# Vector-engine order in the adjacency load phase: first evidence check, first-layer h1 read, and input layer-norm blocks

A Trainium2 kernel in raw Bass, reviewed for correctness before it was run.

## The reference

~~~python
import numpy as np
import jax
import jax.numpy as jnp
def _softmax(x, axis=-1):
    return jax.nn.softmax(x, axis=axis)
def _gelu(x):
    return jax.nn.gelu(x, approximate=True)
def _silu(x):
    return jax.nn.silu(x)
def _sigmoid(x):
    return jax.nn.sigmoid(x)
def _layernorm(x, axis=-1, eps=1e-05):
    m = jnp.mean(x, axis=axis, keepdims=True)
    v = jnp.var(x, axis=axis, keepdims=True)
    return (x - m) / jnp.sqrt(v + eps)
def _scatter_add(tgt, idx, src, axis=0):
    return tgt.at[idx].add(src)
def _segment_sum(src, seg, n):
    return jax.ops.segment_sum(src, seg, n)
kernel_name = 'mk_adj_preln_d1_adj_r2_b7f4cd'
def setup_inputs(seed: int=0):
    np.random.seed(seed)
    _w = jnp.asarray
    def _rec_inputs():
        import jax
        import jax.numpy as jnp
        _gk = jax.random.key(seed)
        x = -0.0005207 + 1.001 * jax.random.normal(jax.random.fold_in(_gk, 1), (4096, 128), jnp.float32)
        _a = jax.random.bernoulli(jax.random.fold_in(_gk, 2), 0.00195312, (4096, 4096))
        _a = jnp.logical_or(_a, jnp.swapaxes(_a, -1, -2))
        _a = jnp.logical_or(_a, jnp.eye(4096, dtype=bool))
        _af = _a.astype(jnp.float32)
        adj = _af
        return (x, adj)
    x, adj = _rec_inputs()
    def _L0_gnn_setup():
        import jax, jax.numpy as jnp
        import numpy as np
        N = 4096
        EMB = 128
        EDGE_P = 0.004
        LN_EPS = 1e-05
        def _layernorm(h, g, b):
            mu = jnp.mean(h, axis=-1, keepdims=True)
            var = jnp.mean(jnp.square(h - mu), axis=-1, keepdims=True)
            return (h - mu) * jax.lax.rsqrt(var + LN_EPS) * g + b
        key = jax.random.key(seed)
        ks = jax.random.split(key, 10)
        x = jax.random.normal(ks[0], (N, EMB), dtype=jnp.float32)
        adj = (jax.random.uniform(ks[1], (N, N)) < EDGE_P).astype(jnp.float32)
        adj = jnp.fill_diagonal(adj, 1.0, inplace=False)
        s = 1.0 / np.sqrt(EMB)
        W1 = jax.random.normal(ks[2], (EMB, EMB), dtype=jnp.float32) * s
        b1 = jax.random.normal(ks[3], (EMB,), dtype=jnp.float32) * s
        W2 = jax.random.normal(ks[4], (EMB, EMB), dtype=jnp.float32) * s
        b2 = jax.random.normal(ks[5], (EMB,), dtype=jnp.float32) * s
        W3 = jax.random.normal(ks[6], (EMB, EMB), dtype=jnp.float32) * s
        b3 = jax.random.normal(ks[7], (EMB,), dtype=jnp.float32) * s
        ones = jnp.ones((EMB,), jnp.float32)
        zeros = jnp.zeros((EMB,), jnp.float32)
        return {'x': x, 'adj': adj, 'W1': W1, 'b1': b1, 'W2': W2, 'b2': b2, 'W3': W3, 'b3': b3, 'g1': ones, 'be1': zeros, 'g2': ones, 'be2': zeros, 'g3': ones, 'be3': zeros}
    _L0_gnn_all = _L0_gnn_setup()
    _L0_gnn_in = {k: v for k, v in _L0_gnn_all.items() if k in ('W1', 'b1', 'W2', 'b2', 'W3', 'b3', 'g1', 'be1', 'g2', 'be2', 'g3', 'be3')}
    del _L0_gnn_all
    return {'x': x, 'adj': adj, 'L0_gnn_W1': _L0_gnn_in['W1'], 'L0_gnn_b1': _L0_gnn_in['b1'], 'L0_gnn_W2': _L0_gnn_in['W2'], 'L0_gnn_b2': _L0_gnn_in['b2'], 'L0_gnn_W3': _L0_gnn_in['W3'], 'L0_gnn_b3': _L0_gnn_in['b3'], 'L0_gnn_g1': _L0_gnn_in['g1'], 'L0_gnn_be1': _L0_gnn_in['be1'], 'L0_gnn_g2': _L0_gnn_in['g2'], 'L0_gnn_be2': _L0_gnn_in['be2'], 'L0_gnn_g3': _L0_gnn_in['g3'], 'L0_gnn_be3': _L0_gnn_in['be3']}
def reference(x, adj, L0_gnn_W1, L0_gnn_b1, L0_gnn_W2, L0_gnn_b2, L0_gnn_W3, L0_gnn_b3, L0_gnn_g1, L0_gnn_be1, L0_gnn_g2, L0_gnn_be2, L0_gnn_g3, L0_gnn_be3):
    import jax
    import jax.numpy as jnp
    def _L0_gnn_ref(x, adj, W1, b1, W2, b2, W3, b3, g1, be1, g2, be2, g3, be3):
        import jax, jax.numpy as jnp
        import numpy as np
        N = 4096
        EMB = 128
        EDGE_P = 0.004
        LN_EPS = 1e-05
        def _layernorm(h, g, b):
            mu = jnp.mean(h, axis=-1, keepdims=True)
            var = jnp.mean(jnp.square(h - mu), axis=-1, keepdims=True)
            return (h - mu) * jax.lax.rsqrt(var + LN_EPS) * g + b
        dinv = jnp.sum(adj, axis=-1) ** (-0.5)
        A = adj * dinv[:, None] * dinv[None, :]
        h1 = x @ W1 + b1
        n1 = _layernorm(jax.nn.relu(A @ h1) + h1, g1, be1)
        h2 = n1 @ W2 + b2
        n2 = _layernorm(jax.nn.relu(A @ h2) + n1, g2, be2)
        h3 = n2 @ W3 + b3
        n3 = _layernorm(jax.nn.relu(A @ h3) + n2, g3, be3)
        return n3
    h = jnp.maximum(_layernorm(x, axis=-1), 0.0)
    x = x + _L0_gnn_ref(h, adj, L0_gnn_W1, L0_gnn_b1, L0_gnn_W2, L0_gnn_b2, L0_gnn_W3, L0_gnn_b3, L0_gnn_g1, L0_gnn_be1, L0_gnn_g2, L0_gnn_be2, L0_gnn_g3, L0_gnn_be3)
    return x
_drawn_inputs = setup_inputs
def setup_inputs(seed=0):
    import zlib
    import numpy as np
    out = dict(_drawn_inputs(seed))
    spreads = {'L0_gnn_g1': (1.0, 0.2),
     'L0_gnn_be1': (0.0, 0.1),
     'L0_gnn_g2': (1.0, 0.2),
     'L0_gnn_be2': (0.0, 0.1),
     'L0_gnn_g3': (1.0, 0.2),
     'L0_gnn_be3': (0.0, 0.1)}
    factors = {}
    for name, (base, spread) in spreads.items():
        noise = np.random.default_rng([zlib.crc32(name.encode()), seed]).standard_normal(out[name].shape)
        drawn = base * np.exp(spread * noise) if base else spread * noise
        out[name] = jnp.asarray(drawn.astype(out[name].dtype))
    for name, factor in factors.items():
        out[name] = (out[name] * factor).astype(out[name].dtype)
    return out
~~~

## The kernel before

This version passed the check below.

Parts that the change does not touch are left out, as marked.

~~~python
from contextlib import ExitStack
import concourse.bass as bass
from concourse import mybir
FP32 = mybir.dt.float32
FP16 = mybir.dt.float16
FP8 = mybir.dt.float8e4
I32 = mybir.dt.int32
ALU = mybir.AluOpType
ACT = mybir.ActivationFunctionType
AX = mybir.AxisListType
P = 128
N = 4096
E = 128
T = N // P
CW = 512
NC = N // CW
TC = CW // P
LAYERS = 3
EPS = 1e-5
HS_SCALE = 4096.0
ACT_SHARE = ("act", "dve", "act", "dve", "act")
UNIT = 2048
SLOTS = 4
UPPER = [(k, c, min(UNIT, N - c)) for k in range(T) for c in range(k * P, N, UNIT)]
UPPER_OF = [[u for u, (kk, _, _) in enumerate(UPPER) if kk == k] for k in range(T)]
LUNIT = 512
LSLOTS = 5
LOWER = [(k, c, min(LUNIT, k * P - c)) for k in range(T) for c in range(0, k * P, LUNIT)]
PARTS = 16
NA = 5
XPARTS = 4
SPARE = NC - NA
AHEAD = 5
USES, USES_OF, LAST_MIRROR = [("xT", 0, 0, "act"), ("h1", 0, 0, "dve")], [], [None] * T
_left = [(k, j) for k in range(T) for j in range(0, k, TC)]
_mirrors = 0
for _k in range(T):
# ... lines 38 to 43 left out
    for _to, _j in list(_left):
        if _to == _k or (len(USES) - _first < AHEAD and _to < T - 5 and _j + TC <= min(_k, _to)):
            _left.remove((_to, _j))
            LAST_MIRROR[_to] = len(USES)
# ... lines 48 to 50 left out
BEHIND = 3
AT_ONCE = 2
SCALED = 1
def reads(engine, use):
    return sum(u[3] == engine for u in USES[:use + 1])
ITEMS = [(l, c, c * TC, TC) for l in range(LAYERS) for c in range(NC)]
_l, _c, _t, _n = ITEMS.pop()
ITEMS += [(_l, _c, _t, _n // 2), (_l, _c - 2, _t + _n // 2, _n // 2)]
LAST = 2 * NC
PACE, G_LAG, N_LAG, H_LAG, VERIFY = 12, 14, 29, 33, 2
WIDE = 4
FIRST_AT = [0] * NA + [(q - NA + 1) * T for q in range(NA, NC)]
FIRST_AT += [(NC - NA + max(WIDE, q - NC + 1)) * T for q in range(NC, LAST)]
FIRST_AT += [FIRST_AT[-1] + max(2, q - LAST + 1) * T for q in range(LAST, len(ITEMS))]
BACK_AT = []
# ... lines 66 to 68 left out
SUM_AT = BACK_AT[-2] + 18
EV_UPPER = 0
EV_LOWER = EV_UPPER + len(UPPER)
EV_DIAG = EV_LOWER + len(LOWER)
EV_LO = EV_DIAG + NC
EV_END = EV_LO + LAYERS * T
_NORM = ["y", "stats", "moments", "variance", "rstd", "centred"]
_NEXT = ["n_transposed", "nT_copied", "projected", "h", "h_kept", "h_scaled", "hs_stored"]
_LAYER = ["row_transposed", "rowT_copied", "summed", "dinv_fetched", "residual_fetched", "scaled"]
STEPS = ([["row_summed", "dinv_found", "dinv_kept"] + _NORM + ["n"] + _NEXT]
         + [_LAYER + _NORM + ["gained", "n"] + _NEXT] * (LAYERS - 1)
         + [_LAYER + _NORM + ["gained", "n", "result"]])
def tile_begins(stage, i):
# ... lines 82 to 84 left out
def general_sync(nc, sp, m):
    for stage in range(LAYERS + 1):
        with sp.Fori(0, T) as i:
            sp.wait_ge(m.step, tile_begins(stage, i))
            sp.dma_start(m.row[:, :], m.adj[bass.ts(i, P), :]).then_inc(m.row_in, 16)
            if stage in (0, LAYERS):
                sp.dma_start(m.xt[:, :], m.x[bass.ts(i, P), :]).then_inc(m.x_in, 16)
            if stage == LAYERS:
                sp.wait_ge(m.step, after(stage, i, "result"))
                sp.dma_start(m.out[bass.ts(i, P), :], m.result[:, :]).then_inc(m.stored, 16)
    sp.wait_ge(m.stored, 16 * T)
def general_tensor(nc, pe, m):
    for stage in range(LAYERS + 1):
        with pe.Fori(0, T) as i:
            if stage:
# ... lines 100 to 108 left out
                last.then_inc(m.step, 1)
            if stage < LAYERS:
                pe.wait_ge(m.step, after(stage, i, "n"))
                nc.tensor.transpose(m.bank[1][:, 0:P], m.n[:, :], m.ident[:, :]).then_inc(m.step, 1)
# ... lines 113 to 115 left out
def general_scalar(nc, act, m):
    for stage in range(LAYERS + 1):
        with act.Fori(0, T) as i:
            if stage:
# ... lines 120 to 122 left out
                last.then_inc(m.step, 1)
            if stage < LAYERS:
                act.wait_ge(m.step, after(stage, i, "n_transposed"))
                nc.scalar.activation(m.nT[:, :], m.bank[1][:, 0:P], ACT.Copy).then_inc(m.step, 1)
def general_pool(nc, pool, m):
    for stage in range(LAYERS + 1):
        with pool.Fori(0, T) as i:
            if stage == 0:
# ... lines 131 to 136 left out
def general_vector(nc, dve, m):
    def carry():
        nc.vector.memset(m.carrier[:, :], 0.0)
    nc.vector.memset(m.eps[:, :], EPS).then_inc(m.step, 1)
    for stage in range(LAYERS + 1):
        with dve.Fori(0, T) as i:
            def then(ins, step):
# ... lines 144 to 172 left out
            else:
                then(nc.vector.tensor_scalar(m.n[:, :], m.y[:, :], 0.0, None, ALU.max), "n")
            if stage < LAYERS:
                dve.wait_ge(m.step, after(stage, i, "projected"))
                then(nc.vector.tensor_tensor(m.h[:, :], m.bank[2][:, 0:E], m.b[:, stage, :], ALU.add), "h")
# ... lines 178 to 186 left out
def build(nc, x, adj, w, b, g, be, out):
# ... lines 188 to 191 left out
    with ctx:
        def sb(name, shape, dt):
            return ctx.enter_context(nc.sbuf_tensor(name, shape, dt))
        def sem(name):
            return ctx.enter_context(nc.semaphore(name))
# ... lines 197 to 201 left out
        ident8 = sb("ident8", [P, P], FP8)
        w_sb = sb("w_sb", [P, LAYERS, E], FP32)
        b_bc = sb("b_bc", [P, LAYERS, E], FP32)
        g_bc = sb("g_bc", [P, LAYERS, E], FP32)
        be_bc = sb("be_bc", [P, LAYERS, E], FP32)
        evidence = sb("evidence", [P, EV_END], FP32)
        rs_part = sb("rs_part", [P, T, PARTS], FP32)
# ... lines 209 to 245 left out
        bank = [ctx.enter_context(nc.psum_tensor(f"bank{i}", [P, CW], FP32)) for i in range(NC)]
        def tiles(ap):
            return ap.rearrange("p (t e) -> p t e", e=E)
        x_in = [sem(f"x_in{i}") for i in range(XPARTS)]
        params_in = sem("params_in")
        x_again = sem("x_again")
        slot_in = [sem(f"slot_in{i}") for i in range(SLOTS)]
# ... lines 253 to 350 left out
        def _(pool):
# ... lines 352 to 370 left out
            for k in range(T):
                if k % TC == 0 and k // TC + 1 < NC:
                    rstd_of_x(k // TC + 1)
                pool.wait_ge(converted, UPPER_OF[k][-1] + 1)
# ... lines 375 to 389 left out
                l, _, t0, nt = ITEMS[q]
                pool.wait_ge(zg_ok, q + 1)
                nc.gpsimd.tensor_tensor(nres[:, t0:t0 + nt, :], tiles(yb[:, q % 2, :])[:, 0:nt, :],
                                        be_bc[:, l:l + 1, :].to_broadcast([P, nt, E]), ALU.add).then_inc(n_ok, 1)
            for q in range(len(ITEMS)):
                l, _, _, nt = ITEMS[q]
                if q == LAST:
                    pool.wait_ge(acc_done, LAST)
                    pool.dma_start(xb, x_v).then_inc(x_again, 16)
                    pool.wait_ge(x_again, 16)
                    nc.gpsimd.tensor_tensor(xb, xb, be_bc[:, LAYERS - 1:LAYERS, :].to_broadcast([P, T, E]),
                                            ALU.add).then_inc(xb_ok, 1)
                pool.wait_ge(mv_ok, q + 1)
                if q >= 2:
                    pool.wait_ge(z_ok, q - 1)
                chain(nc.gpsimd.tensor_scalar(vare[:, q % 2, 0:nt], mv[:, q % 2, 0:nt, 1], EPS, None, ALU.add))
                last = nc.gpsimd.tensor_tensor(rstd[:, q % 2, 0:nt], vare[:, q % 2, 0:nt], mhalf[:, 0:nt], ALU.pow)
                if q < LAST:
                    chain(last)
                    pool.wait_ge(nmean_ok, q + 1)
                    last = nc.gpsimd.tensor_tensor(nmr[:, q % 2, :], nmean[:, q % 2, :], rstd[:, q % 2, :], ALU.mult)
                last.then_inc(rstd_ok, 1)
                if q < LAST:
                    shift(q)
            with unless_clean(pool):
                general_pool(nc, pool, m)
        @block.scalar
        def _(act):
            tx = T // XPARTS
            for i in range(XPARTS):
                act.dma_start(x_sb[:, i * tx:(i + 1) * tx, :], x_v[:, i * tx:(i + 1) * tx, :]).then_inc(x_in[i], 16)
                if i == 0:
                    for l in range(LAYERS):
                        act.dma_start(w_sb[:, l, :], w[l]).then_inc(params_in, 16)
                        act.dma_start(b_bc[:, l, :], b[l].partition_broadcast(P)).then_inc(params_in, 16)
                        act.dma_start(g_bc[:, l, :], g[l].partition_broadcast(P)).then_inc(params_in, 16)
                        act.dma_start(be_bc[:, l, :], be[l].partition_broadcast(P)).then_inc(params_in, 16)
            def convert(u):
                k, c0, width = UPPER[u]
                act.wait_ge(slot_in[u % SLOTS], 16 * (u // SLOTS + 1))
                nc.scalar.activation(adj8[:, k, c0:c0 + width], stage[:, u % SLOTS, 0:width], ACT.Copy,
                                     accum_out=rs_part[:, k, u - UPPER_OF[k][0]:u - UPPER_OF[k][0] + 1],
                                     saturate=False).then_inc(converted, 1)
            def read_spare(use, k):
                kind, i, n, engine = USES[use]
                if engine != "act":
                    return
                act.wait_ge(spare_filled, use + 1)
                src = bank[NA + use % SPARE]
                if kind == "xT":
                    if i >= 2:
                        act.wait_ge(h1_ok, i - 1)
                    nc.scalar.activation(xT[:, i % 2, :], src[:, :], ACT.Copy).then_inc(read_by["act"], 1)
                else:
                    k, i = i
                    nc.scalar.activation(adj8[:, k, i * P:(i + n) * P], src[:, 0:n * P], ACT.Copy,
                                         accum_out=rs_part[:, k, 2 + i // TC:3 + i // TC],
                                         saturate=False).then_inc(read_by["act"], 1)
            def high_1(k):
                act.wait_ge(dinv_ok, k + 1)
                act.wait_ge(h1_ok, k // TC + 1)
                nc.scalar.activation(hs_a[:, k, 0, :], nres[:, k, :], ACT.Copy,
                                     scale=dinv_in[:, k:k + 1]).then_inc(hi1_ok, 1)
            act.wait_ge(parts_zero, 1)
            read_spare(0, 0)
            for k in range(T):
                if k == T - 5:
                    act.wait_ge(h1_ok, NC)
                uses, units = USES_OF[k], UPPER_OF[k]
                half = (len(uses) + 1) // 2
                convert(units[0])
                for use in uses[:half]:
                    read_spare(use, k)
                if k >= SCALED:
                    high_1(k - SCALED)
                for u in units[1:]:
                    convert(u)
                for use in uses[half:]:
                    read_spare(use, k)
            for k in range(T - SCALED, T):
                high_1(k)
            def relu_out(q):
                _, bk, _, nt = ITEMS[q]
                act.wait_ge(acc_done, q + 1)
                if q == 0:
                    act.wait_ge(checked, len(UPPER))
                if q >= 2:
                    act.wait_ge(back_ps, q - 1)
                nc.scalar.activation(reluT[:, q % 2, 0:nt * P], bank[bk][:, 0:nt * P], ACT.Relu).then_inc(relu_ok, 1)
            def standardise(q):
                act.wait_ge(rstd_ok, q + 1)
                y = tiles(yb[:, q % 2, :])
                for t in range(TC):
                    last = nc.scalar.activation(y[:, t, :], y[:, t, :], ACT.Identity, bias=nmr[:, q % 2, t:t + 1],
                                                scale=rstd[:, q % 2, t:t + 1])
                last.then_inc(z_ok, 1)
            def copy_nT(q):
                act.wait_ge(nT_ps, q + 1)
                if q:
                    act.wait_ge(h_ps, q)
                nc.scalar.activation(nT[:, 0, :], bank[ITEMS[q][1]][:, :], ACT.Copy).then_inc(nT_ok, 1)
            def high(q):
                l, _, t0, nt = ITEMS[q]
                act.wait_ge(h_ok, q + 1)
                for t in range(nt):
                    k = t0 + t
                    last = nc.scalar.activation(hs_of[l + 1][:, k, 0, :], tiles(hb[:, 0, :])[:, t, :], ACT.Copy,
                                                scale=dinv_in[:, k:k + 1])
                last.then_inc(hi_ok, 1)
            order = []
            for q in range(LAST):
                order.append((max(FIRST_AT[q], BACK_AT[q] - 10), relu_out, q))
                order.append((BACK_AT[q] + 12, standardise, q))
                order.append((BACK_AT[q] + N_LAG, copy_nT, q))
                order.append((BACK_AT[q] + H_LAG + 2, high, q))
            for _, step, q in sorted(order, key=lambda entry: entry[0]):
                step(q)
            for q in range(LAST, len(ITEMS)):
                relu_out(q)
            with unless_clean(act):
                general_scalar(nc, act, m)
        @block.vector
        def _(dve):
            def check(u):
                _, _, width = UPPER[u]
                dve.wait_ge(slot_in[u % SLOTS], 16 * (u // SLOTS + 1))
                if u >= 2:
                    dve.wait_ge(checked, u - 1)
                src = stage[:, u % SLOTS, 0:width]
                nc.vector.scalar_tensor_tensor(out=junk[:, u % 2, 0:width], in0=src, scalar=1.0, in1=src,
                                               op0=ALU.is_equal, op1=ALU.not_equal,
                                               accum_out=evidence[:, EV_UPPER + u:EV_UPPER + u + 1],
                                               saturate=False).then_inc(checked, 1)
            def verify(v):
                k, c0, width = LOWER[v]
                dve.wait_ge(lslot_in[v % LSLOTS], 16 * (v // LSLOTS + 1))
                src = lslot[v % LSLOTS][:, 0:width]
                nc.vector.scalar_tensor_tensor(out=src, in0=src, scalar=1.0, in1=adj8[:, k, c0:c0 + width],
                                               op0=ALU.mult, op1=ALU.not_equal,
                                               accum_out=evidence[:, EV_LOWER + v:EV_LOWER + v + 1]
                                               ).then_inc(verified, 1)
            def verify_diagonal(d):
                dve.wait_ge(diag_ps, d + 1)
                if d:
                    dve.wait_ge(diag_ok, d)
                first = d * TC * (T + 1)
                own = adj8[:, :, :].rearrange("p t (s n) -> p (t s) n", n=P)[:, first:first + (TC - 1) * (T + 1) + 1:T + 1, :]
                nc.vector.scalar_tensor_tensor(out=diag_out, in0=tiles(bank[NC - 2 + d % 2][:, :]), scalar=1.0, in1=own,
                                               op0=ALU.mult, op1=ALU.not_equal,
                                               accum_out=evidence[:, EV_DIAG + d:EV_DIAG + d + 1],
                                               saturate=False).then_inc(diag_ok, 1)
            def norm_x(i):
                if i % (NC // XPARTS) == 0:
                    dve.wait_ge(x_in[i // (NC // XPARTS)], 16)
                for t in range(TC):
                    last = nc.vector.bn_stats(st0[:, t, :], x_sb[:, i * TC + t, :])
                last.then_inc(stat0, 1)
                dve.wait_ge(stat0, i + 1)
                if i:
                    dve.wait_ge(rstd0_ok, i)
                for t in range(TC):
                    last = nc.vector.bn_aggr(mv0[:, t, :], st0[:, t, :])
                last.then_inc(mv0_ok, 1)
                dve.wait_ge(mv0_ok, i + 1)
                for t in range(TC):
                    xt = x_sb[:, i * TC + t, :]
                    last = nc.vector.tensor_scalar(xt, xt, mv0[:, t, 0:1], 0.0, ALU.subtract, ALU.max)
                last.then_inc(relu0_ok, 1)
            def h_1(i, src):
                dve.wait_ge(rstd0_ok, i + 1)
                for t in range(TC):
                    k = i * TC + t
                    last = nc.vector.scalar_tensor_tensor(out=nres[:, k, :], in0=tiles(src)[:, t, :],
                                                          scalar=rstd0[:, k:k + 1], in1=b_bc[:, 0, :],
                                                          op0=ALU.mult, op1=ALU.add)
                last.then_inc(h1_ok, 1)
            def read_spare(use, k):
                kind, i, n, engine = USES[use]
                if engine != "dve":
                    return
                dve.wait_ge(spare_filled, use + 1)
                src = bank[NA + use % SPARE]
                if kind == "h1":
                    h_1(i, src[:, :])
                    dve.wait_ge(h1_ok, i + 1)
                    nc.vector.memset(tick[:, :], 0.0).then_inc(read_by["dve"], 1)
                else:
                    k, i = i
                    nc.vector.tensor_scalar(adj8[:, k, i * P:(i + n) * P], src[:, 0:n * P], 0.0, 0.0, ALU.add, ALU.add,
                                            accum_out=rs_part[:, k, 2 + i // TC:3 + i // TC],
                                            saturate=False).then_inc(read_by["dve"], 1)
            def low_1(k):
                dve.wait_ge(hi1_ok, k + 1)
                nc.vector.scalar_tensor_tensor(out=hs_a[:, k, 1, :], in0=nres[:, k, :], scalar=dinv_in[:, k:k + 1],
                                               in1=hs_a[:, k, 0, :], op0=ALU.mult, op1=ALU.subtract,
                                               accum_out=evidence[:, EV_LO + k:EV_LO + k + 1]).then_inc(lo1_ok, 1)
            dve.wait_ge(ident_ok, 1)
            nc.vector.tensor_copy(ident8[:, :], ident[:, :], saturate=False).then_inc(const_ok, 1)
            dve.wait_ge(parts_zero, 1)
            norm_x(0)
            dve.wait_ge(params_in, 16 * 4 * LAYERS)
            read_spare(1, 0)
            for k in range(T):
                if k == T - 5:
                    dve.wait_ge(read_by["act"], reads("act", USES_OF[k][0] - 1))
                uses, units = USES_OF[k], UPPER_OF[k]
                half = (len(uses) + 1) // 2
                check(units[0])
                for use in uses[:half]:
                    read_spare(use, k)
                if k >= SCALED:
                    low_1(k - SCALED)
                for u in units[1:]:
                    check(u)
                for use in uses[half:]:
                    read_spare(use, k)
                if k % TC == 0 and k // TC + 1 < NC:
                    norm_x(k // TC + 1)
            for k in range(T - SCALED, T):
                low_1(k)
            dve.wait_ge(dout_ok, 1)
            def residual(q):
                l, bk, t0, nt = ITEMS[q]
                dve.wait_ge(back_ps, q + 1)
                if 2 <= q < LAST:
                    dve.wait_ge(n_ok, q - 1)
                y = tiles(yb[:, q % 2, :])
                for t in range(nt):
                    k = t0 + t
                    last = nc.vector.scalar_tensor_tensor(out=y[:, t, :], in0=tiles(bank[bk][:, :])[:, t, :],
                                                          scalar=dinv_out[:, k:k + 1], in1=nres[:, k, :],
                                                          op0=ALU.mult, op1=ALU.add)
                last.then_inc(y_ok, 1)
                dve.wait_ge(y_ok, q + 1)
                for t in range(nt):
                    last = nc.vector.bn_stats(st[:, t, :], y[:, t, :])
                last.then_inc(stat_ok, 1)
                dve.wait_ge(stat_ok, q + 1)
                if q >= 2:
                    dve.wait_ge(rstd_ok, q - 1)
                for t in range(nt):
                    last = nc.vector.bn_aggr(mv[:, q % 2, t, :], st[:, t, :])
                last.then_inc(mv_ok, 1)
                if q < LAST:
                    dve.wait_ge(mv_ok, q + 1)
                    nc.vector.tensor_scalar(nmean[:, q % 2, :], mv[:, q % 2, :, 0], -1.0, None,
                                            ALU.mult).then_inc(nmean_ok, 1)
            def gain(q):
                l, _, _, nt = ITEMS[q]
                y = tiles(yb[:, q % 2, :])[:, 0:nt, :]
                dve.wait_ge(z_ok, q + 1)
                nc.vector.tensor_tensor(y, y, g_bc[:, l:l + 1, :].to_broadcast([P, nt, E]), ALU.mult).then_inc(zg_ok, 1)
            def result(q):
                _, _, t0, nt = ITEMS[q]
                y = tiles(yb[:, q % 2, :])
                dve.wait_ge(rstd_ok, q + 1)
                for t in range(nt):
                    last = nc.vector.tensor_scalar(y[:, t, :], y[:, t, :], mv[:, q % 2, t, 0:1],
                                                   rstd[:, q % 2, t:t + 1], ALU.subtract, ALU.mult)
                last.then_inc(z_ok, 1)
                gain(q)
                dve.wait_ge(zg_ok, q + 1)
                dve.wait_ge(xb_ok, 1)
                nc.vector.tensor_tensor(nres[:, t0:t0 + nt, :], y[:, 0:nt, :], xb[:, t0:t0 + nt, :],
                                        ALU.add).then_inc(n_ok, 1)
            def bias(q):
                l, bk, _, nt = ITEMS[q]
                dve.wait_ge(h_ps, q + 1)
                if q:
                    dve.wait_ge(lo_ok, q)
                nc.vector.tensor_tensor(tiles(hb[:, 0, :]), tiles(bank[bk][:, :]),
                                        b_bc[:, l + 1:l + 2, :].to_broadcast([P, nt, E]), ALU.add).then_inc(h_ok, 1)
            def low(q):
                l, _, t0, nt = ITEMS[q]
                hs = hs_of[l + 1]
                dve.wait_ge(h_ok, q + 1)
                dve.wait_ge(hi_ok, q + 1)
                for t in range(nt):
                    k = t0 + t
                    ev = EV_LO + (l + 1) * T + k
                    last = nc.vector.scalar_tensor_tensor(out=hs[:, k, 1, :], in0=tiles(hb[:, 0, :])[:, t, :],
                                                          scalar=dinv_in[:, k:k + 1], in1=hs[:, k, 0, :],
                                                          op0=ALU.mult, op1=ALU.subtract,
                                                          accum_out=evidence[:, ev:ev + 1])
                last.then_inc(lo_ok, 1)
            def sum_up(_):
                dve.wait_ge(verified, len(LOWER))
                dve.wait_ge(lo_ok, LAST)
                dve.wait_ge(diag_ok, NC)
                nc.vector.tensor_scalar(evidence[:, EV_LO:EV_END], evidence[:, EV_LO:EV_END], 0.0, None,
                                        ALU.mult).then_inc(ev_step, 1)
                dve.wait_ge(ev_step, 1)
                nc.vector.tensor_reduce(ev_sum[:, :], evidence[:, :], AX.X, ALU.add).then_inc(ev_step, 1)
            def verdict(_):
                dve.wait_ge(ev_ps, 1)
                nc.vector.tensor_scalar(clean[:, :], bank[0][0:1, 0:1], 0.0, None, ALU.is_equal).then_inc(clean_ok, 1)
            order = [(SUM_AT, 2, sum_up, 0), (BACK_AT[-1] + 20, 1, verdict, 0)]
            for q in range(LAST):
                order.append((BACK_AT[q], 6, residual, q))
                order.append((BACK_AT[q] + G_LAG, 2, gain, q))
                order.append((BACK_AT[q] + H_LAG, 2, bias, q))
                order.append((BACK_AT[q] + H_LAG + 3, 3, low, q))
            for d in range(NC):
                order.append((BACK_AT[NC + d // 2] + 7, 1, verify_diagonal, d))
            for q in range(LAST, len(ITEMS)):
                order.append((BACK_AT[q], 6, residual, q))
                order.append((BACK_AT[q] + 9, 8, result, q))
            v, now = 0, 0
            for at, length, step, arg in sorted(order, key=lambda entry: entry[0]):
                while v < len(LOWER) and (now + VERIFY <= at or step is sum_up):
                    verify(v)
                    v, now = v + 1, now + VERIFY
                step(arg)
                now = max(now, at) + length
            with unless_clean(dve):
                dve.wait_ge(out_done, 16 * (len(ITEMS) - LAST))
                general_vector(nc, dve, m)
        @block.tensor
        def _(pe):
            def fill_spare(use, k):
                kind, i, n, _ = USES[use]
                if use >= SPARE:
                    engine = USES[use - SPARE][3]
                    pe.wait_ge(read_by[engine], reads(engine, use - SPARE))
                dst = bank[NA + use % SPARE]
                if kind == "xT":
                    pe.wait_ge(relu0_ok, i + 1)
                    for t in range(TC):
                        last = nc.tensor.transpose(dst[:, t * P:(t + 1) * P], x_sb[:, i * TC + t, :], ident[:, :])
                elif kind == "h1":
                    xT_use = USES.index(("xT", i, 0, "act"))
                    pe.wait_ge(read_by["act"], reads("act", xT_use))
                    for t in range(TC):
                        last = nc.tensor.matmul(dst[:, t * E:(t + 1) * E], xT[:, i % 2, t * P:(t + 1) * P],
                                                w_sb[:, 0, :], start=True, stop=True)
                else:
                    k, i = i
                    pe.wait_ge(converted, UPPER_OF[i + n - 1][-1] + 1)
                    for t in range(n):
                        last = nc.tensor.matmul(dst[:, t * P:(t + 1) * P], adj8[:, i + t, k * P:(k + 1) * P],
                                                ident8[:, :], start=True, stop=True)
                last.then_inc(spare_filled, 1)
            def product(q, k, part):
                l, bk, t0, nt = ITEMS[q]
                last = nc.tensor.matmul(bank[bk][:, 0:nt * P], hs_of[l][:, k, part, :],
                                        adj8[:, k, t0 * P:(t0 + nt) * P],
                                        start=(k == 0 and part == 0), stop=(k == T - 1 and part == 1))
                if k == T - 1 and part == 1:
                    last.then_inc(acc_done, 1)
            def accumulate(qs, k):
                for part in range(2):
                    for q in qs:
                        product(q, k, part)
            def diagonal(d):
                if d == 0:
                    pe.wait_ge(lo_ok, NC)
                if d >= 2:
                    pe.wait_ge(diag_ok, d - 1)
                for t in range(TC):
                    k = d * TC + t
                    last = nc.tensor.matmul(bank[NC - 2 + d % 2][:, t * P:(t + 1) * P], adj8[:, k, k * P:(k + 1) * P],
                                            ident8[:, :], start=True, stop=True)
                last.then_inc(diag_ps, 1)
            def back(q):
                _, bk, _, nt = ITEMS[q]
                pe.wait_ge(relu_ok, q + 1)
                for t in range(nt):
                    last = nc.tensor.transpose(bank[bk][:, t * P:(t + 1) * P], reluT[:, q % 2, t * P:(t + 1) * P],
                                               ident[:, :])
                last.then_inc(back_ps, 1)
            def transpose_n(q):
                _, bk, t0, nt = ITEMS[q]
                pe.wait_ge(n_ok, q + 1)
                for t in range(nt):
                    last = nc.tensor.transpose(bank[bk][:, t * P:(t + 1) * P], nres[:, t0 + t, :], ident[:, :])
                last.then_inc(nT_ps, 1)
            def project(q):
                l, bk, _, nt = ITEMS[q]
                pe.wait_ge(nT_ok, q + 1)
                for t in range(nt):
                    last = nc.tensor.matmul(bank[bk][:, t * E:(t + 1) * E], nT[:, 0, t * P:(t + 1) * P],
                                            w_sb[:, l + 1, :], start=True, stop=True)
                last.then_inc(h_ps, 1)
            pe.wait_ge(ident_ok, 1)
            fill_spare(0, 0)
            pe.wait_ge(params_in, 16 * 4 * LAYERS)
            fill_spare(1, 0)
            pe.wait_ge(const_ok, 1)
            for k in range(T + BEHIND):
                uses = USES_OF[k] if k < T else []
                at_once = AT_ONCE if k >= BEHIND else len(uses)
                for use in uses[:at_once]:
                    fill_spare(use, k)
                uses = uses[at_once:]
                if k < BEHIND:
                    continue
                pe.wait_ge(lo1_ok, k - BEHIND + 1)
                turns = [(n + 1) * 2 * NA // (len(uses) + 1) for n in range(len(uses))]
                n_mm = 0
                for part in range(2):
                    for q in range(NA):
                        for use, turn in zip(uses, turns):
                            if turn == n_mm:
                                fill_spare(use, k)
                        product(q, k - BEHIND, part)
                        n_mm += 1
            due = {}
            for q in range(len(ITEMS) - 1):
                due.setdefault(BACK_AT[q], []).append((back, q))
                if q < LAST:
                    due.setdefault(BACK_AT[q] + N_LAG, []).append((transpose_n, q))
                    due.setdefault(BACK_AT[q] + H_LAG, []).append((project, q))
            for d in range(NC):
                due.setdefault(BACK_AT[NC + d // 2] + 1, []).append((diagonal, d))
            g = 0
            def products(qs, k):
                nonlocal g
                accumulate(qs, k)
# ... lines 808 to 845 left out
_PARAMS = ["W", "b", "g", "be"]
def kernel(**inputs):
# ... lines 848 to 853 left out
    for name in ["x", "adj"] + [f"L0_gnn_{p}{l + 1}" for p in _PARAMS for l in range(LAYERS)]:
        a = _np.ascontiguousarray(inputs[name])
        arrays[f"in_{name}"] = a
        aps[name] = nc.dram_tensor(f"in_{name}", a.shape, _mybir.dt.from_np(a.dtype), kind="ExternalInput").ap()
    out = nc.dram_tensor("out_0", (N, E), _mybir.dt.float32, kind="ExternalOutput").ap()
    w, b, g, be = ([aps[f"L0_gnn_{p}{l + 1}"] for l in range(LAYERS)] for p in _PARAMS)
    build(nc, aps["x"], aps["adj"], w, b, g, be, out)
    r = _run(nc, [arrays], core_ids=[0])
    return r.results[0]["out_0"]
~~~

## The change

The change reorders the vector engine's work while the adjacency matrix streams in. The check of the first adjacency unit now runs before the wait for the parameters and the first h1 read, so the engine has work while the tensor engine prepares that projection. The layer-norm statistics of x blocks 2 to 7 are produced at the end of rows 3, 7, …, 23 instead of 4, 8, …, 24. The Pool engine, which asks for block k // TC + 1 at the start of row k, then finds them ready.

~~~diff
--- before.py
+++ after.py
@@ -586,26 +586,29 @@
             dve.wait_ge(ident_ok, 1)
             nc.vector.tensor_copy(ident8[:, :], ident[:, :], saturate=False).then_inc(const_ok, 1)
             dve.wait_ge(parts_zero, 1)
             norm_x(0)
-            dve.wait_ge(params_in, 16 * 4 * LAYERS)
-            read_spare(1, 0)
             for k in range(T):
                 if k == T - 5:
                     dve.wait_ge(read_by["act"], reads("act", USES_OF[k][0] - 1))
                 uses, units = USES_OF[k], UPPER_OF[k]
                 half = (len(uses) + 1) // 2
                 check(units[0])
+                if k == 0:
+                    dve.wait_ge(params_in, 16 * 4 * LAYERS)
+                    read_spare(1, 0)
                 for use in uses[:half]:
                     read_spare(use, k)
                 if k >= SCALED:
                     low_1(k - SCALED)
                 for u in units[1:]:
                     check(u)
                 for use in uses[half:]:
                     read_spare(use, k)
-                if k % TC == 0 and k // TC + 1 < NC:
-                    norm_x(k // TC + 1)
+                if k == 0:
+                    norm_x(1)
+                if k % TC == TC - 1 and k // TC + 2 < NC:
+                    norm_x(k // TC + 2)
             for k in range(T - SCALED, T):
                 low_1(k)
             dve.wait_ge(dout_ok, 1)
             def residual(q):
~~~

## The check

The check is the build for the chip, then a run in the instruction-level simulator with its race detector on. The run must end, and the outputs must be finite and agree with the reference within bounds. The ways it can end:

A. it passes
B. a data race: two accesses to the same memory (SBUF, PSUM or DRAM) that nothing orders, a PSUM bank conflict among them
C. a semaphore race: a wait that different increments can meet, or an increment or clear that is not ordered with a wait and can change what the wait sees
D. deadlock or hang: instructions wait on each other for ever, whether the build finds the cycle, the simulator stops, or the run times out
E. NaN or inf turns up in an output or on the way
F. wrong values: finite, but they differ from the reference by more than the check allows
G. a read of memory that was never written or still holds another tile's data, or an access out of bounds
H. the build refuses the kernel: no space, an operand or instruction that the hardware rules do not allow, or a check of the builder such as low-precision accumulation
I. the chip stops the program with an error

## The review, before the run

Only the order of the vector stream changes. No instruction, operand or increment is added or removed. The questions are coverage, new wait cycles, and hazards that the old order closed by accident.

**Coverage.** `norm_x(0)` precedes the loop and `norm_x(1)` is at k = 0. `k % TC == TC - 1 and k // TC + 2 < NC` gives k = 3, 7, 11, 15, 19, 23 for blocks 2 to 7. At k = 27 it asks 8 < 8 and stops. Each block runs once and in ascending order, so `stat0`, `mv0_ok` and `relu0_ok` reach i + 1 at the same block as before. `read_spare(1, 0)` is still the engine's first spare read, so the `reads("dve", …)` counts hold.

**Row 0 deadlock.** `check(0)` needs only `slot_in[0]` at 16, because u < 2 skips the `checked` wait. The first fill of slot 0 should need no consumer; the SP stream is not shown. ACT needs `spare_filled` at 1, which PE gives after `relu0_ok` at 1 from `norm_x(0)`. PE then fills use 1 from xT and the parameters. None of these waits for `checked`, so holding the h1 read behind `check(0)` makes no cycle.

**Pool against vector.**
- `norm_x(2)`, at the end of row 3, waits for `rstd0_ok` at 2. That is `rstd_of_x(1)` at Pool row 0, which needs `norm_x(1)` from vector row 0.
- `norm_x(3)`, at the end of row 7, waits for `rstd_of_x(2)` at the start of Pool row 4. `low_1(6)` in the same vector row already required `hi1_ok` at 7, hence `dinv_ok` at 7, so Pool is past row 4.
- The last is `norm_x(7)` in row 23, which needs Pool row 20. `low_1(22)` has already required Pool row 22.

Moving a producer one row earlier can only shorten Pool's wait.

**`mv0`, single-buffered.** Pool's reads of block i − 1 are fenced by `dve.wait_ge(rstd0_ok, i)` before `bn_aggr`. The vector engine also reads it as a scalar in the centring `tensor_scalar`.
- From block 0 to 1, `spare_filled` at 2 follows PE's `relu0_ok` wait, so the reads are done.
- From block 1 to 2, `check(4)` in row 2 waits for `checked` at 3, which is `check(2)` in row 1, issued after `norm_x(1)`. This precedes the end of row 3.
- In the one-unit rows from 16 on, the check of row 18 waits for that of row 16. That lies between the ends of rows 15 and 19.

**`st0`.** Its reader `bn_aggr` is waited for through `mv0_ok` inside the same block.

**`tick`.** `check(0)` used to follow the first `memset(tick)`, so `check(2)`'s wait for `checked` at 1 covered it. It no longer does. `norm_x(1)` still lies between that memset and any later h1 read, and its `stat0` and `mv0_ok` waits cover it.

**`nres`.** `read_spare` itself waits for `h1_ok` before going on, so `low_1(0)` reads finished values.

**`x_sb`.** Each block touches only its own tiles after `x_in[i // 2]`. PE transposes only after `relu0_ok`. The fences at `T - 5` come after row 23.

**`junk` and `evidence`.** Unit and column order are unchanged. `junk` may share storage with a later buffer, since `relu_out(0)` waits for all of `checked`; that wait is kept.

**PSUM.** Use 1 still reads bank 6 after `spare_filled` at 2 and releases it through `read_by["dve"]`.

**Numerics.** Inputs and formulas are identical, and `b_bc` is still read after the full `params_in` wait.

The place that deserves least trust is the early `check(0)`, because SP's first load conditions and any storage shared with `junk` lie in omitted lines. Nothing visible suggests a dependency on the first h1 read.

Chances: A 91%, B 3%, C 1%, D 3%, E 0.5%, F 0.5%, G 0.5%, H 0.4%, I 0.1%.

Forecast: A

## The result

The version passed the check.

## Which parts matter

Each of these was run through the same check:

- the change without its part at lines 590 to 591 (from `dve.wait_ge(params_in, 16 * 4 * LAYERS)`) of the kernel before: failed with a data race ("RaceCondition: Single-core race (core 0) / WRITE(tick) without proper synchronization with prior op WRITE(tick) which is DVE instruction #18, but this WRITE is only synchronized with DVE instructions through #17. / Prior Instruction I-2143 : DVE Memset wait:S[h1_ok]>=1 out=[dt.float32@tick_set:[[1, 128], [1, 1]]] mode=Const constant=0  update:S[spare_read_dve]++1")
- the change without its part at lines 598 to 598 (from `for use in uses[:half]:`) of the kernel before: deadlocked ("DeadlockException: Deadlock detected! / simulate(): machine quiescent with 13 timeline(s) still parked — deadlock: /   core 0 I-1380: parked on SemWait { wait: SyncWait { sync_type: semaphore, id: 135, ant_name: Some("h1_ok"), wait_mode: sem_ge_imm, wait_value: Some(1), wait_reg: None }, receive_overhead_ns: 8 }")
- the change without its part at lines 606 to 607 (from `if k % TC == 0 and k // TC + 1 < NC:`) of the kernel before: passed the check

## Why

The change moves calls within one in-order vector stream. Three things had to be checked: that each call still runs exactly once, that no call now waits for something behind itself, and that every same-engine reuse of a small buffer still has a semaphore wait in between.

**The first h1 read runs once.** The two lines deleted before the loop and the block added at `if k == 0:` are two halves of one move, and the runs decide both.
- With the old call kept as well, `read_spare(1, 0)` ran twice and failed with a data race on `tick`. Counting the vector stream from one gives `ident8` as 1, `norm_x(0)` as 2 to 13, the four h1 operations as 14 to 17, and the memset as 18. In the second call, `dve.wait_ge(h1_ok, i + 1)` is already met by the first call's increment at 17. Nothing therefore ordered the second memset behind 18, as the message says.
- With the new call absent, the run deadlocked with an instruction parked on `h1_ok` at 1. The first h1 read would have given that value. By code order, `high_1(0)` on the scalar engine, in its row 1, waits for it, and `low_1(0)` in vector row 1 waits for `hi1_ok` from `high_1(0)`. The message does not name the parked engine.

**`tick` in the accepted order.** `check(0)` now precedes the first memset, so the wait for `checked` at 1 in `check(2)` no longer covers it. `norm_x(1)` at the end of row 0 does. Its `dve.wait_ge(stat0, i + 1)` and `dve.wait_ge(mv0_ok, i + 1)` are met by operations issued after the memset. The next h1 read has a nearer fence of its own: its wait for `h1_ok` at i + 1 is met by its own four operations, which are also issued after that memset. The doubled call lacked this fence, because it repeated i = 0.

**`check(0)` before the h1 read.** It waits only for `slot_in[0]`, because `if u >= 2` skips the other wait. Nothing shown on the path to use 1 (`relu0_ok`, the scalar engine's first xT copy, `params_in`) needs `checked`.

**Layer-norm blocks.** `norm_x(0)`, `norm_x(1)` at k = 0, and k = 3, 7, …, 23 cover blocks 0 to 7 once each, in order. `k // TC + 2 < NC` stops at k = 27, where 8 < 8 is false. The new schedule passes, and the version with the old schedule and the moved check also passes. The row shift is thus accepted by the check but not needed to pass it.

**`mv0`.** Before overwriting it, `norm_x(i)` waits for `rstd0_ok` at i, which covers the Pool reads. The vector engine's own reads in the centring `tensor_scalar` have a fence inside the next call: `dve.wait_ge(stat0, i + 1)` stands before `bn_aggr` and is met by the `bn_stats` operations of block i, which are issued after those reads. This fence moves with the call. The row fences that the review lists come on top of it: `spare_filled` at 2 between blocks 0 and 1, `check(4)` waiting for `check(2)` between blocks 1 and 2, and the check of row 18 waiting for that of row 16.

**Small slips, not run.** Without `if k == 0: norm_x(1)`, `norm_x(2)`, if the stream reached it, would bring `stat0` only to 2 and wait for 3. With `+ 1` left in the bound, k = 27 would call `norm_x(8)`, past the eight blocks.

**What is not settled.** No run removed a single fence around `mv0`, so their roles rest on reading. The Pool stream around `rstd_of_x` and the construction of `USES_OF` are partly left out.

## On a chip

The pass shows order and values but not the time, so whether the earlier check and layer-norm blocks save anything on a chip is not shown. The Trainium skill's VectorE page says that on trn2 a Vector operation can read stale data from the one just before it when no semaphore stands between them. The code has waits at the places traced, but nothing shown ran them on hardware.

## The review in hindsight

The forecast was right. The steps that led to it were the coverage count ("Each block runs once and in ascending order") and the search for waits that the old order had supplied by accident.

The `tick` and `mv0` paragraphs name real fences but leave out the nearest ones, the later read's own wait for `h1_ok` at i + 1 and the `stat0` wait before `bn_aggr`. The `tick` paragraph saw that `check(0)` no longer followed the memset and that `norm_x(1)` "still lies between that memset and any later h1 read". The run with the h1 read doubled confirmed that this buffer is policed: two memsets with no fresh wait between them were reported as a race.

The place ranked least certain held. The review gave least trust to "the early `check(0)`", while the two failing runs concern the h1 read being issued exactly once. The review stated that as "No instruction, operand or increment is added or removed" and "still the engine's first spare read". The step "hence `dinv_ok` at 7, so Pool is past row 4" also leans on Pool lines that are left out. The pass agrees with it but does not test it.

## What to carry to other kernels

When a call is moved in one engine's stream, count that it runs exactly once. Here a second call gave a data race, because its wait was already met by the first call's increment, and a missing call gave a deadlock. Then list each scratch buffer the call touches and find the wait that now separates successive uses, since the old order may have supplied one incidentally. A wait on a value reached earlier does not order the operations issued after that increment.
